# A change to a kernel

A Trainium2 kernel in raw Bass. Each change is traced through the code before it is run; then its result is given, and at the end why.

## The inputs

From the reference program:

~~~python
kernel_name = 'mk_conv_attn_hybrid_d2_conv_nhwc128_r4_942bb1'
~~~

The reference program's inputs, by name, type and shape:

~~~text
x: float32 [16, 56, 56, 32]
L0_conv_norm1_g: float32 [32]
L0_conv_norm1_b: float32 [32]
L0_conv_qkv_w: float32 [96, 32]
L0_conv_qkv_b: float32 [96]
L0_conv_out_w: float32 [32, 32]
L0_conv_out_b: float32 [32]
L0_conv_pe_table: float32 [4, 169]
L0_conv_norm2_g: float32 [32]
L0_conv_norm2_b: float32 [32]
L0_conv_mlp_w1: float32 [128, 32]
L0_conv_mlp_b1: float32 [128]
L0_conv_mlp_w2: float32 [32, 128]
L0_conv_mlp_b2: float32 [32]
L1_attn_Wq: float32 [32, 32]
L1_attn_bq: float32 [32]
L1_attn_Wk: float32 [32, 32]
L1_attn_bk: float32 [32]
L1_attn_Wv: float32 [32, 32]
L1_attn_bv: float32 [32]
L1_ffn_gate_w: float32 [16, 32]
L1_ffn_gate_b: float32 [16]
L1_ffn_weight1: float32 [16, 33, 128]
L1_ffn_weight2: float32 [16, 129, 32]
~~~

## The kernel

This version passes the check below. Parts that the changes do not touch are left out, as marked.

~~~python
from contextlib import ExitStack
import numpy as np
import concourse.bass as bass
from concourse import mybir
F32 = mybir.dt.float32
F16 = mybir.dt.float16
ALU = mybir.AluOpType
ACT = mybir.ActivationFunctionType
AX_X = mybir.AxisListType.X
B, H, W, C = 16, 56, 56, 32
S = H * W
WS, SHIFT, NH = 7, 3, 4
HD = C // NH
HIDDEN = 4 * C
L = WS * WS
GB = 4
G = B // GB
NC = H // WS
CT = WS * W
NU = W // WS // 2
HALO = H + SHIFT
SP = W // 2
PI = S // SP
T = 128
NT = -(-S // T)
TL = S - (NT - 1) * T
KN = 448
NK = S // KN
QC = 4 * T
NQ = -(-S // QC)
E, TOP, EH = 16, 8, 128
DEPTH = 4
# ... lines 33 to 38 stand in the diff
VS_BV = VS_FOLD + 1
VS_STAGE0 = VS_BV + 2
# ... lines 41 to 47 stand in the diff
def shape_constants():
    p = np.arange(128)
    c = np.zeros((128, NCONST), np.float32)
    def put(name, value):
        at, w = CONST[name]
        c[:, at:at + w] = value
# ... lines 54 to 64 left out
    for g in range(128 // C):
        for i in range(C - 1):
# ... lines 67 to 74 stand in the diff
def conv_attention_moe(nc, a, cst_d, out):
    ctx = ExitStack()
    with ctx:
        ctx.enter_context(nc.allow_non_contiguous_dma("small weights, token rows"))
        def sb(name, shape, dt=F32):
            return ctx.enter_context(nc.sbuf_tensor(name, shape, dt))
        def sem(name):
# ... lines 82 to 87 stand in the diff
        w1f = sb("w1f", [128, GB, HIDDEN])
        w2t = sb("w2t", [128, C])
# ... lines 90 to 93 left out
        wbd = sb("wbd", [128, 3, 128])
        wsum = sb("wsum", [128, GB])
# ... lines 96 to 106 stand in the diff
        gn = sb("gn", [128, G, 4])
        bns = sb("bns", [128, NC, 6])
        mb = sb("mb", [128, 16])
        tok = sb("tok", [128, B, NT, C])
        ximg = sb("ximg", [128, G * HALO, W])
        xf = ximg[:, :, :].rearrange("p r c -> p (r c)")[:, 0:B * NT * C].rearrange(
# ... lines 113 to 115 left out
        at = [0]
        def carve(n, parts=128):
            v = arena[0:parts, at[0]:at[0] + n]
            at[0] += n
            assert at[0] <= ARENA
            return v
        xin = carve(GB * SP * C, PI).rearrange("p (b n c) -> p b n c", b=GB, c=C)
        xin2 = carve(2 * GB * SP * C, PI).rearrange("p (i n b c) -> p i n b c", i=2, b=GB, c=C)
        at[0] = 0
# ... lines 125 to 140 left out
        t1 = carve(CT)
# ... lines 142 to 162 stand in the diff
        lg = carve(S)
        pe_ = carve(S)
# ... lines 165 to 175 left out
        ps = ctx.enter_context(nc.psum_tensor("ps", [128, 8, 512], F32))
        def cv(name, parts=128, at_=0):
            o, w = CONST[name]
            return cst[at_:at_ + parts, o:o + w]
        G1, B1N, QB, KB, VB, OB, G2, B2N, M2B, M1B = range(10)
# ... lines 181 to 184 left out
        s_clear = sem("cleared")
        s_vec = sem("setup_vector_steps")
# ... lines 187 to 189 left out
        s_xt = sem("input_transposed")
        s_xorder = sem("input_ordered")
        s_xe = sem("input_evacuated")
        s_gsd = sem("groupnorm_std")
        s_clear2 = sem("attention_cleared")
        s_pow = sem("pow_steps")
        conv = {n: sem("conv_" + n) for n in (
# ... lines 197 to 205 stand in the diff
        block = ctx.enter_context(nc.Block())
# ... lines 207 to 209 left out
        def col(v):
            return v.rearrange("(n o) -> n o", o=1)
        def image(g, row, rows):
            return ximg[:, bass.ds(g * HALO + row, rows), :]
        def tile_rows(t):
            return T if t < NT - 1 else TL
        def chunk_tiles(c):
            return range(4 * c, min(4 * c + 4, NT))
# ... lines 218 to 227 left out
        NSTEP = len(steps2)
# ... lines 229 to 238 left out
        out_at = [x + LAG + 1 for x in last_of]
# ... lines 240 to 274 stand in the diff
            for rows, bank, k, n in blocks:
                for m in range(bank, bank + k):
# ... lines 277 to 282 left out
        def score_no(w):
            return w + 1 - sum(v < w for v in row_unit.values())
        def place_of(w, last):
# ... lines 286 to 292 stand in the diff
            count = [0]
            def load(dst, src):
                sp.dma_start(dst, src).then_inc(s_w, 16)
                count[0] += 1
            def load_input(g):
                if g:
                    sp.wait_ge(s_xorder, g)
# ... lines 300 to 309 left out
            for k, v in ((G1, a["L0_conv_norm1_g"]), (B1N, a["L0_conv_norm1_b"]), (QB, qkvb[0:C]), (KB, qkvb[C:2 * C]),
                         (VB, qkvb[2 * C:3 * C]), (OB, a["L0_conv_out_b"]), (G2, a["L0_conv_norm2_g"]),
                         (B2N, a["L0_conv_norm2_b"]), (M2B, a["L0_conv_mlp_b2"])):
                load(pv[0:C, k:k + 1], col(v))
            load_input(1)
# ... lines 315 to 325 stand in the diff
            for b in range(PB):
                load(gateb[E * b:E * (b + 1), :], col(a["L1_ffn_gate_b"]))
            sp.wait_ge(s_w, 16 * vectors)
# ... lines 329 to 334 left out
            xa_g = xa_d.rearrange("(g p) n -> g p n", g=G)
            res_g = res_d.rearrange("(g p) n -> g p n", g=G)
            with sp.Fori(0, G) as g:
                with sp.Fori(0, NC) as c:
                    it = g * NC + c
                    sp.wait_ge(conv["rt"], it + 1)
                    sp.dma_start(xa_g[bass.ds(g, 1), :, bass.ds(c * CT, CT)].rearrange("o p n -> (o p) n"), xa[:, :])\
                      .then_inc(conv["stored"], 16)
# ... lines 343 to 362 stand in the diff
            sp.dma_start(w2b, a["L1_ffn_weight2"][:, EH:EH + 1, :].rearrange("e h o -> h e o")).then_inc(moe["weights"], 16)
            for h in range(B // PB):
                sp.wait_ge(moe["add"], NT * (h + 1))
                for k in range(PB * h, PB * (h + 1)):
                    b = (k - 1) % B
                    sp.dma_start(out_d[b, 0:(NT - 1) * T, :].rearrange("(t p) c -> p t c", p=T), tok[:, k, 0:NT - 1, :])\
                      .then_inc(moe["stored"], 16)
                    sp.dma_start(out_d[b, (NT - 1) * T:S, :], tok[0:TL, k, NT - 1, :]).then_inc(moe["stored"], 16)
            sp.wait_ge(moe["stored"], 32 * B)
# ... lines 372 to 381 stand in the diff
            pool.wait_ge(s_clear, 5)
            def subtract(v, u):
# ... lines 384 to 386 left out
                pool.tensor_tensor(s3, s3, mx[0:113, i, :].rearrange("p (m o) -> p m o", o=1)
                                   .broadcast_to([113, GB * NH, L]), ALU.subtract).then_inc(conv["sub"], 1)
# ... lines 389 to 399 left out
                pool.tensor_tensor(rt[:, :], t1[:, :], xa[:, :], ALU.add).then_inc(conv["rt"], 1)
# ... lines 401 to 421 left out
            residual(G * NC - 2)
# ... lines 423 to 450 stand in the diff
                image_steps(i * 2 + 2, 0)
            image_steps(B - 1, 1)
            for x in range(LAG + 2):
# ... lines 454 to 459 stand in the diff
            tab = a["L0_conv_pe_table"].rearrange("h (y x) -> h y x", x=2 * WS - 1)
            act.wait_ge(s_clear, 2)
# ... lines 462 to 475 left out
            def square(n, k, bank, bias=None):
# ... lines 477 to 565 left out
            for j in range(GB):
                gelu(G * NC - 1, j)
# ... lines 568 to 587 stand in the diff
                act.activation(q2[p][96:97, QC * c:QC * c + n], ps[96:97, w % SB, 0:n], ACT.Copy).then_inc(att["exp"], 1)
# ... lines 589 to 597 stand in the diff
                    for w_, m, rows, n, _ in units[x]:
                        w = place_of(w_, last)
# ... lines 600 to 608 stand in the diff
                        else:
                            max_row(b, p, turn_at[x], row_unit[turn_at[x]])
# ... lines 611 to 621 stand in the diff
                image_steps(i * 2 + 1, 1)
# ... lines 623 to 648 left out
        def _(dve):
            steps = [0]
            def step(ins, wait=True):
                steps[0] += 1
                ins.then_inc(s_vec, 1)
                if wait:
                    dve.wait_ge(s_vec, steps[0])
            def bcast(v, n):
                return v.rearrange("p (o c) -> p o c", o=1).broadcast_to([v.shape[0], n, v.shape[1]])
# ... lines 658 to 684 left out
            def mask(name, n):
                return cv(name).rearrange("p (j o) -> p j o", o=1).broadcast_to([128, GB, n])
            for i in range(3):
                dve.tensor_tensor(wbd[:, i, :].rearrange("p (j c) -> p j c", j=GB), bcast(wrep[:, i, :], GB), mask("blk4", C),
                                  ALU.mult)
# ... lines 690 to 703 stand in the diff
            step(dve.tensor_scalar(wp[:, 0:256], wbd[:, 0:2, :].rearrange("p i c -> p (i c)"), pv[:, G1:G1 + 1], None,
# ... lines 705 to 708 left out
            dve.tensor_scalar(bv[:, SQM:SQM + GB], cv("blk4"), float(HD) ** -0.5, None, ALU.mult)
# ... lines 710 to 713 left out
            dve.tensor_scalar(bv[:, BQM:BQM + GB], cv("blk4"), bv[:, 16:17], None, ALU.mult)
            dve.tensor_scalar(bv[:, BKH:BKH + NH], cv("head4"), bv[:, BK:BK + 1], None, ALU.mult)
# ... lines 716 to 725 left out
            def group_norm(n):
                g, c = place(n)
                mean = gn[:, bass.ds(g, 1), 0]
                rstd = gn[:, bass.ds(g, 1), 3]
                xg3 = xg[:, :].rearrange("p (r c) -> p r c", c=W)
                src = image(g, c * WS, WS)
# ... lines 732 to 756 left out
            def values_copy(v, u):
                dve.wait_ge(conv["vprod"], v + 1)
                dve.tensor_tensor(vs[0:113, u % 2, :].rearrange("p (m a c) -> p m a c", a=2, c=C),
                                  ps[0:113, VB_, 0:2 * GB * C].rearrange("p (m a c) -> p m a c", a=1, c=C)
                                  .broadcast_to([113, 2 * GB, 2, C]),
                                  cv("vhead", 113).rearrange("p (m a c) -> p m a c", m=1, a=2)
                                  .broadcast_to([113, 2 * GB, 2, C]), ALU.mult).then_inc(conv["vcopy"], 1)
# ... lines 764 to 779 left out
                    last = dve.tensor_scalar(kz[:, h, :], ps[:, ZB, 0:CT], cv("head4")[:, h:h + 1],
                                             bv[:, BKH + h:BKH + h + 1], ALU.mult, ALU.add)
# ... lines 782 to 843 left out
            attention_norm(G * NC - 2)
# ... lines 845 to 891 stand in the diff
                dve.reciprocal(rden[0:rows, 0:k], o4[:, :, C]).then_inc(att["rden"], 1)
# ... lines 893 to 934 stand in the diff
                image_steps(i * 2 + 2, 0)
            image_steps(B - 1, 1, last=True)
            for x in range(LAG + 3):
# ... lines 938 to 945 stand in the diff
# ... lines 946 to 989 left out
        def _(pe):
            def ident(n):
                return cv("ident", n)[:, 0:n]
# ... lines 993 to 1164 left out
            for j in range(GB):
                if j == 3:
                    pe.wait_ge(ln[2]["norm"], n)
                hidden(n, j)
            mlp_out(n)
# ... lines 1170 to 1204 stand in the diff
                c, tiles, _ = steps2[x]
                n = chunk_cols(c)
                if x == first_of[c]:
                    pe.wait_ge(att["exp"], b * NUNIT + 2 + row_unit[c] if c else
                               1 if isinstance(b, int) and b == 0 else b * NUNIT + 2 + row_unit[NQ] - NUNIT)
                for w, m, rows, n, mine in units[x]:
                    k = place_of(w, last_image)
                    bank, done = turn(k, 1 if isinstance(b, int) and b == 0 else NUNIT, SB)
# ... lines 1213 to 1222 left out
            def key_sums(b, p, x, last_image=False):
                c, tiles, _ = steps2[x]
                n = chunk_cols(c)
                pe.wait_ge(att["exp"], 1 + b * NUNIT + place_of(units[x][-1][0], last_image) + 1)
                if x == first_of[c] and not (isinstance(b, int) and b == 0 and c == 0):
                    pe.wait_ge(att["o"], b * NQ + c)
                for t, at_ in tiles:
                    parts = 4 if t == NT - 1 and n == QC else 1
# ... lines 1231 to 1237 stand in the diff
            def out_values(b, c):
# ... lines 1239 to 1245 stand in the diff
                for c, late in chunks_at(out_at, x):
# ... lines 1247 to 1253 left out
            def image_steps(b, p, first=False, last=False):
# ... lines 1255 to 1263 stand in the diff
                    if x in turn_at and not (last and turn_at[x] == NQ):
                        c = turn_at[x]
                        bank, done = turn(row_unit[c], 1 if isinstance(b, int) and b == 0 else NUNIT, SB)
                        if c == NQ:
                            max_row(b + 1, 1 - p, 0, bank, 1 + b * NUNIT + done)
# ... lines 1269 to 1277 stand in the diff
                image_steps(i * 2 + 1, 1)
# ... lines 1279 to 1364 left out
~~~

## The check

Each version is built for the chip and then run in the instruction-level simulator with its race detector on. The run must end, and the outputs must be finite and agree with the reference within bounds. A version can fail by a data race, a semaphore race, a deadlock, NaN or inf, wrong values, a read of memory that it has not written, or a refusal by the build. The simulator fills memory that was never written with NaN and refuses most reads of bytes that still belong to an earlier tile. The race detector takes semaphore waits and drains, with what follows from them, as order. Queue order serves between TensorE's matmuls and transposes, except in the row-tile case below; on another engine it does not order a compute instruction's write after an earlier compute instruction's read, whatever the distance. It also counts as data races, when nothing orders them, two engines on one PSUM bank and 32-partition quadrant, reads included; two matmuls from different row tiles of one tiling mode into one bank and quadrant; and two Pool instructions in which different Q7 cores both read or both write the same 16 partitions, the cores being counted from each operand's start partition. A wait on an engine's compute instruction covers its earlier compute instructions. Most reads of SBUF or PSUM bytes last written under another tensor's name are refused, padding included.

## Change 1, to the kernel above

~~~diff
--- before.py
+++ after.py
@@ -33,6 +33,7 @@
 LAG = 2
 PB = 8
 NEG = -3.0e38
+FP = NK * NT
 VS_GN = 2 * G
 VS_REP = VS_GN + 2
 VS_FOLD = VS_REP + 4
@@ -41,7 +42,7 @@
 CONST = {}
 _at = 0
 for _n, _w in (("ident", 128), ("negident", 128), ("center", 128), ("mean", 128), ("vhead", 2 * C), ("blk4", GB),
-               ("head4", NH), ("blk8", PB), ("vmix", 128), ("lo_q", 1), ("lo_k", 1), ("one", 8), ("eps", 1)):
+               ("head4", NH), ("blk8", PB), ("vmix", 128), ("one", 8), ("eps", 1)):
     CONST[_n] = (_at, _w)
     _at += _w
 NCONST = _at
@@ -67,8 +68,6 @@
             mix[i, g * C + i], mix[C - 1, g * C + i] = 1, -1
         mix[C, g * C + C - 1] = 1
     put("vmix", mix)
-    put("lo_q", -(p[:, None] // C == 1).astype(np.float32))
-    put("lo_k", -(p[:, None] // C == 2).astype(np.float32))
     put("one", 1.0)
     put("eps", 1e-5)
     return c
@@ -82,6 +81,7 @@
             return ctx.enter_context(nc.semaphore(name))
         xa_d = nc.dram_tensor("xa_scratch", (B * C, S), F32, kind="Internal").ap()
         res_d = nc.dram_tensor("res_scratch", (B * C, S), F32, kind="Internal").ap()
+        qk_d = nc.dram_tensor("qk_scratch", (4, B * C, S), F16, kind="Internal").ap()
         cst = sb("cst", [128, NCONST])
         wp = sb("wp", [128, 4 * 128])
         w1t = sb("w1t", [128, HIDDEN])
@@ -96,11 +96,13 @@
         wgate = sb("wgate", [128, GB, E])
         pv = sb("pv", [128, 16])
         bv = sb("bv", [128, 17])
-        wqr = sb("wqr", [96, 3, C])
-        wkr = sb("wkr", [96, 3, C])
+        wqkraw = sb("wqkraw", [128, 2, C])
+        wqk = sb("wqk", [128, 2, 128])
+        bqk = sb("bqk", [128, 2])
+        negid = sb("negid", [128, 128], F16)
+        mq = sb("mq", [128, 8], F16)
         wvb = sb("wvb", [C + 1, C + 1])
         wvo = sb("wvo", [128, C + 1])
-        wva = sb("wva", [96, 2 * C])
         gateb = sb("gateb", [128, 1])
         relb = sb("relb", [128, NH, L])
         relr = sb("relr", [128, NH, L])
@@ -142,21 +144,24 @@
         xa = carve(CT)
         rt = carve(CT)
         at[0] = 0
-        xr = carve(S, 96)
-        q2 = [carve(S // 2).bitcast(F16) for _ in range(2)]
-        k2 = [carve(S // 2).bitcast(F16) for _ in range(2)]
-        hi = carve(2 * KN).bitcast(F16).rearrange("p (i n) -> p i n", i=4)
+        xgr = [carve(S) for _ in range(2)]
+        rgr = [carve(S) for _ in range(2)]
+        hl = carve(4 * S // 2).bitcast(F16).rearrange("p (k n) -> p k n", k=4)
+        q2 = [xgr[i][:, 0:S // 2].bitcast(F16) for i in range(2)]
+        k2 = [xgr[i][:, S // 2:S].bitcast(F16) for i in range(2)]
+        at[0] = 2 * S
         pk = carve(DEPTH * 2 * QC).rearrange("p (i n) -> p i n", i=DEPTH)
-        vf = [carve(NT * C).rearrange("p (t n) -> p t n", t=NT) for _ in range(2)]
         ua = carve(QC)
-        res = [carve(NT * C).rearrange("p (t c) -> p t c", t=NT) for _ in range(2)]
-        mxp = carve(5 * 8).rearrange("p (t n) -> p t n", t=5)
-        mq = carve(8)
         rden = carve(8)
         oa = carve(2 * 4 * C).rearrange("p (i t c) -> p i t c", i=2, t=4)
         lnc = carve(NT * C).rearrange("p (t c) -> p t c", t=NT)
+        assert at[0] <= 4 * S
+        at[0] = 4 * S
         lnq = carve(NT * C).rearrange("p (t c) -> p t c", t=NT)
+        at[0] = 6 * S
+        vf = [carve(NT * C).rearrange("p (t n) -> p t n", t=NT) for _ in range(2)]
         lnv = carve(5 * NT).rearrange("p (i t) -> p i t", i=5)
+        mxp = carve(2 * (FP + 1)).rearrange("p (i n) -> p i n", i=2)
         half = sb("half", [128, NT])
         at[0] = 0
         xft = carve(S)
@@ -197,9 +202,10 @@
             "xg", "qk", "qz", "kz", "score", "vprod", "bias", "max", "sub", "exp", "sum", "rsum", "prob", "ptrans", "pcopy_a",
             "pcopy_b", "vcopy", "av", "oc", "hid", "gelu", "y", "t1", "rt", "stored")}
         ln = [{n: sem(f"norm{k + 1}_{n}") for n in ("center", "square", "var", "std", "rstd", "norm")} for k in range(3)]
+        prep = {n: sem("prep_" + n) for n in ("load0", "load1", "proj", "hi", "lo", "xt", "xcopy", "rt", "rcopy", "ones", "stored_a", "stored_b")}
         att = {n: sem("attn_" + n) for n in (
-            "load", "prod", "hi", "vprod", "vcopy", "score1", "maxall", "mrow", "score2", "exp",
-            "av", "acopy", "out", "rden", "o", "tok", "ln", "ss", "xf", "ring")}
+            "load0", "load1", "score1", "ring", "maxall", "mrow", "score2", "exp",
+            "av", "acopy", "out", "rden", "o", "tok", "sum", "mean", "diff", "square", "ss", "var", "xf")}
         moe = {n: sem("moe_" + n) for n in (
             "xft", "xftc_v", "xftc_a", "logit", "logitc", "top", "exp", "mk", "mt", "mtc_v", "mtc_a", "pool", "poolc",
             "hid", "gelu", "out", "outc", "outt", "bdo", "scat", "add", "weights", "stored")}
@@ -240,35 +246,30 @@
         over_at = [x + LAG + 2 for x in last_of]
         def chunks_at(when, x):
             return [(c, 0) for c in range(NQ) if when[c] == x] + [(c, 1) for c in range(NQ) if when[c] == x + NSTEP]
-        NV = -(-NT // 7)
-        FP = NK * NT
-        AHEAD = 5 * NK
-        EARLY = 14
-        lead = [("proj", n) for n in range(2 * NK)] + [("value", n) for n in range(NV)] + \
-               [("max", k) for k in range(AHEAD)]
-        jobs = [(0, "max", k) for k in range(AHEAD, FP)]
-        fresh = [x for x in lead if x[0] != "max"]
-        for i, x in enumerate(fresh):
-            jobs.insert(EARLY + (FP - AHEAD - EARLY) * i // len(fresh) + i, (1, *x))
-        jobs += [(1, "max", k) for k in range(AHEAD)]
+        NP = -(-FP // 2)
+        AHEAD = 18
+        assert NP % 2 == 0 and AHEAD % 2 == 0 and NK * 4 % 2 == 0
+        jobs = [(0, u) for u in range(AHEAD, NP)] + [(1, u) for u in range(AHEAD)]
         NJ = len(jobs)
+        def pair_units(u):
+            return range(2 * u, min(2 * u + 2, FP))
+        def last_pair(c):
+            return (min(NK * 4 * (c + 1), FP) - 1) // 2
         def jobs_until(x):
             return min(NJ, NJ * (x + 1) // (NSTEP - 2))
         def jobs_at(x, last):
             part = range(jobs_until(x - 1) if x else 0, jobs_until(x))
-            if last:
-                return [(sum(1 - y[0] for y in jobs[:j]), *jobs[j]) for j in part if not jobs[j][0]]
-            return [(j, *jobs[j]) for j in part]
-        JB = (4, 5, 3, 7)
+            return [(j, *jobs[j]) for j in part if not (last and jobs[j][0])]
+        MB = 4
         def turn(j, total, banks):
             m = j % banks
             return m, (j - banks + 1 if j >= banks else -((total - 1 - m) % banks))
         turn_at, TURN = {}, 1
         for c in range(1, NQ + 1):
-            need = jobs.index((0, "max", min(NK * 4 * (c + 1), FP) - 1) if c < NQ else (1, "max", NK * 4 - 1)) + 1
+            need = jobs.index((0, last_pair(c)) if c < NQ else (1, last_pair(0))) + 1
             turn_at[min(x for x in range(NSTEP) if jobs_until(x) >= need) + TURN] = c
         assert all(x <= (first_of + [NSTEP])[c] - 1 for x, c in turn_at.items()) and len(turn_at) == NQ
-        SB = 3
+        SB, AVB = 3, 3
         units, row_unit, NUNIT = [], {}, 0
         for x, (c, tiles, blocks) in enumerate(steps2):
             units.append([])
@@ -286,7 +287,7 @@
             return w - int(last and w > row_unit[NQ])
         LN_AT = 24
         NX = -(-NT // 4)
-        weights = 5 + 2 + 9 + GB - 1 + 1 + 12 + 2 + PB
+        weights = 5 + 2 + 9 + GB - 1 + 1 + 4 * GB + 2 + PB
         @block.sync
         def _(sp):
             sp.dma_start(cst[:, :], cst_d).then_inc(s_cst, 16)
@@ -315,11 +316,11 @@
             vectors = count[0]
             load(pv[:, M1B:M1B + 1], col(a["L0_conv_mlp_b1"]))
             sp.wait_ge(s_clear, 2)
-            for r in range(3):
-                load(wqr[0:C, r, :], a["L1_attn_Wq"])
-                load(wqr[C:C + 1, r, :], a["L1_attn_bq"].rearrange("(o n) -> o n", o=1))
-                load(wkr[0:C, r, :], a["L1_attn_Wk"])
-                load(wkr[C:C + 1, r, :], a["L1_attn_bk"].rearrange("(o n) -> o n", o=1))
+            for j in range(GB):
+                load(wqkraw[C * j:C * (j + 1), 0, :], a["L1_attn_Wq"])
+                load(wqkraw[C * j:C * (j + 1), 1, :], a["L1_attn_Wk"])
+                load(bqk[C * j:C * (j + 1), 0:1], col(a["L1_attn_bq"]))
+                load(bqk[C * j:C * (j + 1), 1:2], col(a["L1_attn_bk"]))
             load_input(2)
             load(wvb[0:C, 0:C], a["L1_attn_Wv"])
             load(wvb[C:C + 1, 0:C], a["L1_attn_bv"].rearrange("(o n) -> o n", o=1))
@@ -343,20 +344,48 @@
                     sp.dma_start(res_g[bass.ds(g, 1), :, bass.ds(c * CT, CT)].rearrange("o p n -> (o p) n"), rt[:, :])\
                       .then_inc(conv["stored"], 16)
             sp.wait_ge(conv["stored"], 32 * G * NC)
-            xa_b = xa_d.rearrange("(b p) n -> b p n", b=B)
-            res_b = res_d.rearrange("(b p) n -> b p n", b=B)
+            def load_group(g):
+                sp.dma_start(xgr[g % 2], xa_g[g]).then_inc(prep[f"load{g % 2}"], 16)
+                sp.dma_start(rgr[g % 2], res_g[g]).then_inc(prep[f"load{g % 2}"], 16)
+            qk_g = qk_d.rearrange("k (g p) n -> k g p n", g=G)
+            qk_b = qk_d.rearrange("k (b p) n -> k b p n", b=B)
+            load_group(0)
+            load_group(1)
+            def load_image(b, p, first=False):
+                for k, rows in ((0, 0), (1, C), (0, 2 * C)):
+                    src = qk_b[k, b] if isinstance(b, int) else qk_b[k, bass.ds(b, 1)].rearrange("o p n -> (o p) n")
+                    sp.dma_start(q2[p][rows:rows + C, :], src).then_inc(att[f"load{p}"], 16)
+                for k, rows in ((2, 0), (2, C), (3, 2 * C)):
+                    src = qk_b[k, b] if isinstance(b, int) else qk_b[k, bass.ds(b, 1)].rearrange("o p n -> (o p) n")
+                    sp.dma_start(k2[p][rows:rows + C, :], src).then_inc(att[f"load{p}"], 16)
+                v = xf[:, :, b, :] if isinstance(b, int) else xf[:, :, bass.ds(b, 1), :].rearrange("p t o c -> p (t o) c")
+                sp.dma_start(vf[p], v).then_inc(att[f"load{p}"], 16)
+            for g in range(G):
+                for a_, z, done in ((0, 4, "stored_a"), (4, NK, "stored_b")):
+                    sp.wait_ge(prep["hi"], 2 * (NK * g + z))
+                    sp.wait_ge(prep["lo"], 2 * (NK * g + z))
+                    for k in range(4):
+                        sp.dma_start(qk_g[k, g, :, KN * a_:KN * z], hl[:, k, KN * a_:KN * z]).then_inc(prep[done], 16)
+                sp.wait_ge(prep["xt"], NK * (g + 1))
+                sp.wait_ge(prep["rt"], NK * (g + 1))
+                if g < G - 2:
+                    load_group(g + 2)
+                if g == G - 2:
+                    sp.wait_ge(prep["stored_a"], 64)
+                    sp.wait_ge(prep["stored_b"], 64)
+                    sp.wait_ge(prep["xcopy"], NK)
+                    sp.wait_ge(prep["ones"], 3)
+                    load_image(0, 0)
             sp.wait_ge(s_clear2, 1)
-            def load_image(b):
-                if isinstance(b, int):
-                    xa_i, res_i = xa_b[b], res_b[b]
-                else:
-                    xa_i, res_i = (v[bass.ds(b, 1)].rearrange("o p n -> (o p) n") for v in (xa_b, res_b))
-                sp.dma_start(xr[0:C, :], xa_i).then_inc(att["load"], 16)
-                sp.dma_start(xr[2 * C:3 * C, :], res_i).then_inc(att["load"], 16)
-            load_image(0)
-            with sp.Fori(1, B) as b:
-                sp.wait_ge(att["vprod"], b * NV)
-                load_image(b)
+            load_image(1, 1)
+            sp.wait_ge(prep["stored_a"], 64 * G)
+            sp.wait_ge(prep["stored_b"], 64 * G)
+            sp.wait_ge(prep["xcopy"], NK * G)
+            with sp.Fori(1, B // 2) as i:
+                sp.wait_ge(att["av"], (i * 2 - 1) * NSTEP)
+                load_image(i * 2, 0)
+                sp.wait_ge(att["av"], i * 2 * NSTEP)
+                load_image(i * 2 + 1, 1)
             sp.wait_ge(att["xf"], B + 1)
             sp.dma_start(w1e, a["L1_ffn_weight1"].rearrange("e d h -> d e h")).then_inc(moe["weights"], 16)
             sp.dma_start(w2e, a["L1_ffn_weight2"][:, 0:EH, :].rearrange("e h o -> h e o")).then_inc(moe["weights"], 16)
@@ -372,10 +401,7 @@
         @block.gpsimd
         def _(pool):
             pool.memset(relr[:, :, :], 0.0).then_inc(s_clear, 1)
-            pool.memset(wva[:, :], 0.0)
-            pool.memset(wvb[:, :], 0.0)
-            pool.memset(wqr[:, :, :], 0.0)
-            pool.memset(wkr[:, :, :], 0.0).then_inc(s_clear, 1)
+            pool.memset(wvb[:, :], 0.0).then_inc(s_clear, 1)
             pool.memset(half[:, :], -0.5).then_inc(s_clear, 1)
             pool.memset(tok[:, 0, :, :], 0.0).then_inc(s_clear, 1)
             pool.memset(tok[:, 1:B, NT - 1, :], 0.0).then_inc(s_clear, 1)
@@ -423,28 +449,51 @@
             residual(G * NC - 1)
             def slot(b):
                 return 0 if isinstance(b, int) and b == B - 1 else b + 1
+            pool.wait_ge(conv["t1"], G * NC)
+            pool.memset(xf[:, 0:NT - 1, :, C - 1:C], 1.0).then_inc(prep["ones"], 1)
+            pool.wait_ge(prep["ones"], 1)
+            pool.memset(xf[0:TL, NT - 1, :, C - 1:C], 1.0).then_inc(prep["ones"], 1)
+            pool.wait_ge(prep["ones"], 2)
+            pool.memset(xf[TL:T, NT - 1, :, :], 0.0).then_inc(prep["ones"], 1)
+            pool.wait_ge(prep["ones"], 3)
+            pool.wait_ge(prep["stored_a"], 64 * G)
+            pool.wait_ge(prep["stored_b"], 64 * G)
             def tokens(b, p, c):
                 k, rows = len(chunk_tiles(c)), tile_rows(4 * c)
                 i = (NQ * p + c) % 2
+                t = tok[0:rows, bass.ds(slot(b), 1), 4 * c:4 * c + k, :].rearrange("p o t c -> p (o t) c")
+                if c == 0 and isinstance(b, int) and b == 0:
+                    pool.wait_ge(prep["rcopy"], NK * G)
                 pool.wait_ge(att["o"], b * NQ + c + 1)
-                pool.tensor_tensor(tok[0:rows, bass.ds(slot(b), 1), 4 * c:4 * c + k, :].rearrange("p o t c -> p (o t) c"),
-                                   oa[0:rows, i, 0:k, :], res[p][0:rows, 4 * c:4 * c + k, :], ALU.add)\
-                    .then_inc(att["tok"], 1)
-            def normalize_slot(b):
+                pool.tensor_tensor(t, oa[0:rows, i, 0:k, :], t, ALU.add).then_inc(att["tok"], 1)
+            def per_tile(v):
+                return v.rearrange("p (t o) -> p t o", o=1).broadcast_to([128, NT, C])
+            def center_slot(b):
                 k = 0 if isinstance(b, int) and b == B else b
-                pool.wait_ge(att["ln"], b * 5 + 5)
+                pool.wait_ge(att["mean"], b + 1)
+                pool.tensor_tensor(lnv[:, 4, 0:1], lnv[:, 1, 0:1], half[:, 0:1], ALU.mult)
+                tb = tok[:, bass.ds(k, 1), :, :].rearrange("p o t c -> p (o t) c")
+                pool.tensor_tensor(lnc[:, :, :], tb, per_tile(lnv[:, 1, :]), ALU.subtract).then_inc(att["diff"], 1)
+                pool.wait_ge(att["diff"], b + 1)
+                pool.tensor_tensor(lnq[:, :, :], lnc[:, :, :], lnc[:, :, :], ALU.mult).then_inc(att["square"], 1)
+            def normalize_slot(b, p=None):
+                k = 0 if isinstance(b, int) and b == B else b
+                pool.wait_ge(att["var"], b + 1)
                 pool.tensor_tensor(lnv[:, 4, :], lnv[:, 3, :], half[:, :], ALU.pow).then_inc(s_pow, 1)
+                if p is not None:
+                    pool.wait_ge(att[f"load{p}"], b * 56 + 112 - 56 * p)
                 pool.wait_ge(s_pow, b + 1)
                 pool.tensor_tensor(xf[:, :, bass.ds(k, 1), :].rearrange("p t o c -> p (t o) c"), lnc[:, :, :],
-                                   lnv[:, 4, :].rearrange("p (t o) -> p t o", o=1).broadcast_to([128, NT, C]),
-                                   ALU.mult).then_inc(att["xf"], 1)
+                                   per_tile(lnv[:, 4, :]), ALU.mult).then_inc(att["xf"], 1)
             def image_steps(b, p, first=False):
                 for x in range(NSTEP):
                     for c, late in chunks_at(out_at, x):
                         if not (late and first):
                             tokens(b - late, (p + late) % 2, c)
+                    if x == LN_AT + 2:
+                        center_slot(b)
                     if x == LN_AT + 12:
-                        normalize_slot(b)
+                        normalize_slot(b, p)
             image_steps(0, 0, first=True)
             with pool.Fori(0, B // 2 - 1) as i:
                 image_steps(i * 2 + 1, 1)
@@ -454,6 +503,7 @@
                 for c, late in chunks_at(out_at, x):
                     if late:
                         tokens(B - 1, 1, c)
+            center_slot(B)
             normalize_slot(B)
         @block.scalar
         def _(act):
@@ -568,20 +618,25 @@
             log_and_exp()
             square(G * NC - 1, 2, YB)
             root(G * NC - 1, 2)
-            def split_or_copy(b, kind, n, j):
-                bank = JB[j % len(JB)]
-                if kind == "proj":
-                    act.wait_ge(att["prod"], b * (2 * NK) + n + 1)
-                    act.activation(hi[0:96, n % 4, :], ps[0:96, bank, 0:KN], ACT.Copy).then_inc(att["hi"], 1)
-                elif kind == "value":
-                    p = par(b)
-                    act.wait_ge(att["vprod"], b * NV + n + 1)
-                    k = min(7, NT - 7 * n)
-                    if n == NV - 1:
-                        k -= 1
-                        act.activation(vf[p][0:TL, NT - 1, :], ps[0:TL, bank, 2 * C * k:2 * C * k + C], ACT.Copy)
-                    src = ps[:, bank, 0:2 * C * k].rearrange("p (t n) -> p t n", n=2 * C)
-                    act.activation(vf[p][:, 7 * n:7 * n + k, :], src[:, :, 0:C], ACT.Copy).then_inc(att["vcopy"], 1)
+            def high_part(g, n, i):
+                j = 4 * (NK * g + n) + 2 * i
+                act.wait_ge(prep["proj"], 2 * (NK * g + n) + i + 1)
+                if g:
+                    act.wait_ge(prep["stored_a" if n < 4 else "stored_b"], 64 * g)
+                act.activation(hl[:, 2 * i, KN * n:KN * n + KN], ps[:, j % 8, 0:KN], ACT.Identity, bias=bqk[:, i:i + 1])\
+                   .then_inc(prep["hi"], 1)
+            def values_copy(g, n):
+                j = 4 * (NK * g + n) + 1
+                k, rows = len(chunk_tiles(n)), tile_rows(4 * n)
+                act.wait_ge(prep["xt"], NK * g + n + 1)
+                act.activation(xf[0:rows, 4 * n:4 * n + k, GB * g:GB * (g + 1), 0:C - 1],
+                               ps[0:rows, j % 8, 0:128 * k].rearrange("p (t b c) -> p t b c", b=GB, c=C)[:, :, :, 0:C - 1],
+                               ACT.Copy).then_inc(prep["xcopy"], 1)
+            for g in range(G):
+                for n in range(NK):
+                    high_part(g, n, 0)
+                    values_copy(g, n)
+                    high_part(g, n, 1)
             def max_row(b, p, c, w):
                 n = chunk_cols(c)
                 act.wait_ge(att["mrow"], b * NQ + c + 1)
@@ -589,9 +644,8 @@
             def sums_copy(b, c):
                 n = chunk_cols(c)
                 act.wait_ge(att["av"], b * NSTEP + last_of[c] + 1)
-                act.activation(ua[:, 0:n], ps[:, 6, 0:n], ACT.Copy).then_inc(att["acopy"], 1)
+                act.activation(ua[:, 0:n], ps[:, AVB, 0:n], ACT.Copy).then_inc(att["acopy"], 1)
             def image_steps(b, p, first=False, last=False):
-                par_of[0] = p
                 for x in range(NSTEP):
                     if x >= DEPTH or not first:
                         act.wait_ge(att["av"], b * NSTEP + x - DEPTH + 1)
@@ -600,9 +654,6 @@
                         act.wait_ge(att["score2"], b * (NUNIT - NQ) + score_no(w_))
                         act.activation(pk[0:rows, x % DEPTH, QC * m:QC * m + n], ps[0:rows, w % SB, 0:n], ACT.Exp,
                                        scale=float(C) ** -0.5).then_inc(att["exp"], 1)
-                    for j, ahead, kind, n in jobs_at(x, last):
-                        if kind != "max":
-                            split_or_copy(b + ahead, kind, n, j)
                     if x in turn_at and not (last and turn_at[x] == NQ):
                         if turn_at[x] == NQ:
                             max_row(b + 1, 1 - p, 0, row_unit[NQ])
@@ -611,11 +662,6 @@
                     for c, late in chunks_at(summed_at, x):
                         if not (late and first):
                             sums_copy(b - late, c)
-            par_of = [1]
-            def par(b):
-                return 1 - par_of[0]
-            for j, (kind, n) in enumerate(lead):
-                split_or_copy(0, kind, n, j)
             max_row(0, 0, 0, 0)
             image_steps(0, 0, first=True)
             with act.Fori(0, B // 2 - 1) as i:
@@ -690,14 +736,17 @@
             dve.tensor_tensor(wp[:, 256:384].rearrange("p (j c) -> p j c", j=GB), bcast(wrep[:, 3, :], GB), mask("blk4", C),
                               ALU.mult)
             dve.tensor_tensor(wgate[:, :, :], bcast(wrep[:, 4, 0:E], GB), mask("blk4", E), ALU.mult)
+            for i in range(2):
+                dve.tensor_tensor(wqk[:, i, :].rearrange("p (j c) -> p j c", j=GB), bcast(wqkraw[:, i, :], GB),
+                                  mask("blk4", C), ALU.mult)
+            dve.tensor_copy(negid[:, :], cv("negident"))
             for j in range(GB):
-                dve.tensor_scalar(w1f[:, j, :], w1t[:, :], pv[:, G2:G2 + 1], cv("blk4")[:, j:j + 1], ALU.mult, ALU.mult)
-            dve.tensor_copy(wva[0:C, 0:C - 1], cv("ident", C)[:, 0:C - 1])
-            step(dve.tensor_copy(wva[64:96, C:2 * C], cv("ident", 32, 64)[:, 64:96]))
+                last = dve.tensor_scalar(w1f[:, j, :], w1t[:, :], pv[:, G2:G2 + 1], cv("blk4")[:, j:j + 1], ALU.mult,
+                                         ALU.mult)
+            step(last)
             wo = wp[:, 256:384].rearrange("p (j c) -> p j c", j=GB)
             dve.tensor_reduce(wsum[:, :], wo, AX_X, ALU.add)
-            dve.memset(wvb[C:C + 1, C:C + 1], 1.0)
-            step(dve.memset(wva[C:C + 1, C - 1:C], 1.0))
+            step(dve.memset(wvb[C:C + 1, C:C + 1], 1.0))
             dve.scalar_tensor_tensor(wo, wsum[:, :].rearrange("p (j o) -> p j o", o=1).broadcast_to([128, GB, C]),
                                      -1.0 / C, wo, ALU.mult, ALU.add)
             dve.tensor_scalar(wp[:, 384:512], wbd[:, 2, :], pv[:, G1:G1 + 1], None, ALU.mult)
@@ -845,47 +894,52 @@
             normalize(G * NC - 1, 1, XB, xn2[:, :])
             skip_connection(G * NC - 1)
             attention_norm(G * NC - 1)
-            dve.wait_ge(conv["stored"], 32 * G * NC)
-            dve.memset(xr[32:64, :], 0.0).then_inc(s_vec, 1)
-            dve.wait_ge(s_vec, VS_STAGE0 + 1)
-            dve.memset(xr[32:33, :], 1.0)
+            def low_part(g, n, i):
+                j = 4 * (NK * g + n) + 2 * i
+                dve.wait_ge(prep["hi"], 2 * (NK * g + n) + i + 1)
+                if g:
+                    dve.wait_ge(prep["stored_a" if n < 4 else "stored_b"], 64 * g)
+                dve.scalar_tensor_tensor(hl[:, 2 * i + 1, KN * n:KN * n + KN], ps[:, j % 8, 0:KN], bqk[:, i:i + 1],
+                                         hl[:, 2 * i, KN * n:KN * n + KN], ALU.add, ALU.subtract).then_inc(prep["lo"], 1)
+            def residual_copy(g, n):
+                j = 4 * (NK * g + n) + 3
+                k, rows = len(chunk_tiles(n)), tile_rows(4 * n)
+                dve.wait_ge(prep["rt"], NK * g + n + 1)
+                src = ps[0:rows, j % 8, 0:128 * k].rearrange("p (t b c) -> p b t c", b=GB, c=C)
+                if g < G - 1:
+                    dve.tensor_copy(tok[0:rows, GB * g + 1:GB * (g + 1) + 1, 4 * n:4 * n + k, :], src)\
+                       .then_inc(prep["rcopy"], 1)
+                else:
+                    dve.tensor_copy(tok[0:rows, GB * g + 1:B, 4 * n:4 * n + k, :], src[:, 0:GB - 1])
+                    dve.tensor_copy(tok[0:rows, 0:1, 4 * n:4 * n + k, :], src[:, GB - 1:GB]).then_inc(prep["rcopy"], 1)
+            for g in range(G):
+                for n in range(NK):
+                    low_part(g, n, 0)
+                    low_part(g, n, 1)
+                    residual_copy(g, n)
             for p in range(2):
-                dve.memset(vf[p][:, NT - 1, :], 0.0)
                 last = dve.memset(k2[p][96:97, :], 1.0)
             last.then_inc(s_clear2, 1)
-            def consume(b, p, kind, n, j, done):
-                bank = JB[j % len(JB)]
-                if kind == "proj":
-                    dst, m = (q2[p], "lo_q") if n < NK else (k2[p], "lo_k")
-                    cols = slice(KN * (n % NK), KN * (n % NK) + KN)
-                    dve.wait_ge(att["hi"], b * (2 * NK) + n + 1)
-                    dve.scalar_tensor_tensor(dst[0:96, cols], hi[0:96, n % 4, :], cv(m, 96), ps[0:96, bank, 0:KN],
-                                             ALU.mult, ALU.add).then_inc(att["ring"], 1)
-                elif kind == "value":
-                    dve.wait_ge(att["vcopy"], b * NV + n + 1)
-                    k = min(7, NT - 7 * n)
-                    if n == NV - 1:
-                        k -= 1
-                        dve.tensor_copy(res[p][0:TL, NT - 1, :], ps[0:TL, bank, 2 * C * k + C:2 * C * (k + 1)])
-                    dve.tensor_copy(res[p][:, 7 * n:7 * n + k, :],
-                                    ps[:, bank, 0:2 * C * k].rearrange("p (t n) -> p t n", n=2 * C)[:, :, C:2 * C])\
-                       .then_inc(att["ring"], 1)
-                else:
-                    t, m = n // NK, n % NK
-                    c = t // 4
-                    rows, i = tile_rows(t), t % 4
-                    dve.wait_ge(att["score1"], b * FP + n + 1)
-                    dve.tensor_reduce(mxp[0:rows, t % 5, m:m + 1], ps[0:rows, bank, 0:KN], AX_X, ALU.max)\
-                       .then_inc(att["ring"], 1)
-                    if m == NK - 1:
-                        dve.wait_ge(att["ring"], done)
-                        at_ = 4 * ((NQ * p + c) % 2) + i
-                        dve.tensor_reduce(mq[0:rows, at_:at_ + 1], mxp[0:rows, t % 5, 0:NK], AX_X, ALU.max)\
-                           .then_inc(att["maxall"], 1)
+            def consume(b, p, u, j, done):
+                mine = pair_units(u)
+                t, k, at_ = mine[0] // NK, len(mine), MB + 2 * (j % 2)
+                rows = tile_rows(t)
+                assert tile_rows(mine[-1] // NK) == rows
+                dve.wait_ge(att["score1"], done)
+                dve.tensor_reduce(mxp[0:rows, p, 2 * u:2 * u + k], ps[0:rows, at_:at_ + k, 0:KN], AX_X, ALU.max)\
+                   .then_inc(att["ring"], 1)
+                c = mine[-1] // (4 * NK)
+                if u == last_pair(c):
+                    k, rows = len(chunk_tiles(c)), tile_rows(4 * c)
+                    dve.wait_ge(att["ring"], done)
+                    at_ = 4 * ((NQ * p + c) % 2)
+                    dve.tensor_reduce(mq[0:rows, at_:at_ + k],
+                                      mxp[0:rows, p, 4 * NK * c:4 * NK * c + NK * k].rearrange("p (t m) -> p t m", m=NK),
+                                      AX_X, ALU.max).then_inc(att["maxall"], 1)
             def weighted(b, p, c):
                 k, rows = len(chunk_tiles(c)), tile_rows(4 * c)
                 i = (NQ * p + c) % 2
-                o4 = ps[0:rows, 6, 0:(C + 1) * k].rearrange("p (t n) -> p t n", n=C + 1)
+                o4 = ps[0:rows, AVB, 0:(C + 1) * k].rearrange("p (t n) -> p t n", n=C + 1)
                 dve.wait_ge(att["out"], b * NQ + c + 1)
                 if not (isinstance(b, int) and b == 0 and c < 2):
                     dve.wait_ge(att["tok"], b * NQ + c - 1)
@@ -893,42 +947,39 @@
                 dve.wait_ge(att["rden"], b * NQ + c + 1)
                 rd = rden[0:rows, 0:k].rearrange("p (t o) -> p t o", o=1).broadcast_to([rows, k, C])
                 dve.tensor_tensor(oa[0:rows, i, 0:k, :], o4[:, :, 0:C], rd, ALU.mult).then_inc(att["o"], 1)
-            def center_slot(b, part):
+            def sum_slot(b):
                 k = 0 if isinstance(b, int) and b == B else b
                 tb = tok[:, bass.ds(k, 1), :, :].rearrange("p o t c -> p (o t) c")
-                if part == 0:
-                    if not (isinstance(b, int) and b == 0):
-                        dve.wait_ge(att["tok"], b * NQ)
-                        dve.wait_ge(att["xf"], b)
-                    dve.tensor_reduce(lnv[:, 0, :], tb, AX_X, ALU.add).then_inc(att["ln"], 1)
-                elif part == 1:
-                    dve.wait_ge(att["ln"], b * 5 + 1)
-                    dve.tensor_scalar(lnv[:, 1, :], lnv[:, 0, :], 1.0 / C, None, ALU.mult).then_inc(att["ln"], 1)
-                elif part == 2:
-                    dve.wait_ge(att["ln"], b * 5 + 2)
-                    dve.tensor_tensor(lnc[:, :, :], tb, lnv[:, 1, :].rearrange("p (t o) -> p t o", o=1)
-                                      .broadcast_to([128, NT, C]), ALU.subtract).then_inc(att["ln"], 1)
-                elif part == 3:
-                    dve.wait_ge(att["ln"], b * 5 + 3)
-                    dve.tensor_tensor(lnq[:, :, :], lnc[:, :, :], lnc[:, :, :], ALU.mult).then_inc(att["ln"], 1)
-                elif part == 4:
-                    dve.wait_ge(att["ln"], b * 5 + 4)
-                    dve.tensor_reduce(lnv[:, 2, :], lnq[:, :, :], AX_X, ALU.add).then_inc(att["ss"], 1)
-                else:
-                    dve.wait_ge(att["ss"], b + 1)
-                    dve.tensor_scalar(lnv[:, 3, :], lnv[:, 2, :], 1.0 / C, 1e-5, ALU.mult, ALU.add)\
-                       .then_inc(att["ln"], 1)
+                if not (isinstance(b, int) and b == 0):
+                    dve.wait_ge(att["tok"], b * NQ)
+                    dve.wait_ge(att["xf"], b)
+                dve.tensor_reduce(lnv[:, 0, :], tb, AX_X, ALU.add).then_inc(att["sum"], 1)
+            def mean_slot(b):
+                dve.wait_ge(att["sum"], b + 1)
+                dve.tensor_scalar(lnv[:, 1, :], lnv[:, 0, :], 1.0 / C, None, ALU.mult).then_inc(att["mean"], 1)
+            def square_sum(b):
+                dve.wait_ge(att["square"], b + 1)
+                dve.tensor_reduce(lnv[:, 2, :], lnq[:, :, :], AX_X, ALU.add).then_inc(att["ss"], 1)
+            def variance_slot(b):
+                dve.wait_ge(att["ss"], b + 1)
+                dve.tensor_scalar(lnv[:, 3, :], lnv[:, 2, :], 1.0 / C, 1e-5, ALU.mult, ALU.add).then_inc(att["var"], 1)
             def image_steps(b, p, first=False, last=False):
                 for x in range(NSTEP):
                     for c, late in chunks_at(over_at, x):
                         if not (late and first):
                             weighted(b - late, (p + late) % 2, c)
-                    for j, ahead, kind, n in jobs_at(x, last):
-                        consume(b + ahead, (p + ahead) % 2, kind, n, j, b * NJ + len(lead) + j + 1)
-                    if LN_AT <= x < LN_AT + 12 and (x - LN_AT) % 2 == 0:
-                        center_slot(b, (x - LN_AT) // 2)
-            for j, (kind, n) in enumerate(lead):
-                consume(0, 0, kind, n, j, j + 1)
+                    for j, ahead, u in jobs_at(x, last):
+                        consume(b + ahead, (p + ahead) % 2, u, j, b * NJ + AHEAD + j + 1)
+                    if x == LN_AT:
+                        sum_slot(b)
+                    if x == LN_AT + 1:
+                        mean_slot(b)
+                    if x == LN_AT + 8:
+                        square_sum(b)
+                    if x == LN_AT + 9:
+                        variance_slot(b)
+            for u in range(AHEAD):
+                consume(0, 0, u, u, u + 1)
             image_steps(0, 0, first=True)
             with dve.Fori(0, B // 2 - 1) as i:
                 image_steps(i * 2 + 1, 1)
@@ -938,8 +989,10 @@
                 for c, late in chunks_at(over_at, x):
                     if late:
                         weighted(B - 1, 1, c)
-            for part in range(6):
-                center_slot(B, part)
+            sum_slot(B)
+            mean_slot(B)
+            square_sum(B)
+            variance_slot(B)
             dve.wait_ge(att["xf"], B + 1)
             dve.memset(pooled[C:C + 1, :, :], 1.0)
             mstep = [0]
@@ -1170,35 +1223,25 @@
             center_sum(n)
             variance(n, 2)
             pe.wait_ge(ln[2]["norm"], G * NC)
-            def produce(b, p, kind, n, j, done):
-                bank = JB[j % len(JB)]
+            def produce(b, p, u, j, done):
                 if not (isinstance(done, int) and done <= 0):
                     pe.wait_ge(att["ring"], done)
-                if kind == "proj":
-                    if n == 0:
-                        pe.wait_ge(att["load"], b * 32 + 32)
-                    w = wqr if n < NK else wkr
-                    pe.matmul(ps[0:96, bank, 0:KN], w[:, :, :].rearrange("p r c -> p (r c)"),
-                              xr[:, KN * (n % NK):KN * (n % NK) + KN], start=True, stop=True).then_inc(att["prod"], 1)
-                elif kind == "value":
-                    for t in range(7 * n, min(7 * n + 7, NT)):
-                        rows = tile_rows(t)
-                        last = pe.matmul(ps[0:rows, bank, 2 * C * (t % 7):2 * C * (t % 7 + 1)], xr[:, T * t:T * t + rows],
-                                         wva[:, :], start=True, stop=True)
-                    last.then_inc(att["vprod"], 1)
-                else:
+                if u == 0:
+                    pe.wait_ge(att[f"load{p}"], b * 56 + 112 - 56 * p)
+                for n in pair_units(u):
                     t, m = n // NK, n % NK
                     rows = tile_rows(t)
-                    pe.matmul(ps[0:rows, bank, 0:KN], q2[p][0:96, T * t:T * t + rows], k2[p][0:96, KN * m:KN * m + KN],
-                              start=True, stop=True).then_inc(att["score1"], 1)
+                    last = pe.matmul(ps[0:rows, MB + 2 * (j % 2) + n % 2, 0:KN], q2[p][0:96, T * t:T * t + rows],
+                                     k2[p][0:96, KN * m:KN * m + KN], start=True, stop=True)
+                last.then_inc(att["score1"], 1)
             def max_row(b, p, c, w, done=0):
-                pe.wait_ge(att["maxall"], b * NT + chunk_tiles(c)[-1] + 1)
+                pe.wait_ge(att["maxall"], b * NQ + c + 1)
                 if not (isinstance(done, int) and done <= 0):
                     pe.wait_ge(att["exp"], done)
                 for t in chunk_tiles(c):
                     rows, i = tile_rows(t), t % 4
                     at_ = 4 * ((NQ * p + c) % 2) + i
-                    last = pe.matmul(ps[96:97, w % SB, T * i:T * i + rows], mq[:, at_:at_ + 1], cv("negident")[:, 0:rows],
+                    last = pe.matmul(ps[96:97, w % SB, T * i:T * i + rows], mq[:, at_:at_ + 1], negid[:, 0:rows],
                                      start=True, stop=True)
                 last.then_inc(att["mrow"], 1)
             def second_pass(b, p, x, last_image):
@@ -1231,7 +1274,7 @@
                     w = n // parts
                     for h in range(parts):
                         g = h if parts > 1 else t % 4
-                        last = pe.matmul(ps[C * g:C * (g + 1), 6, w * h:w * h + w], vf[p][:, t, :],
+                        last = pe.matmul(ps[C * g:C * (g + 1), AVB, w * h:w * h + w], vf[p][:, t, :],
                                          pk[:, x % DEPTH, at_ + w * h:at_ + w * h + w],
                                          start=(t < 4), stop=(t >= NT - 4), skip_group_check=True)
                 last.then_inc(att["av"], 1)
@@ -1239,7 +1282,7 @@
                 pe.wait_ge(att["acopy"], b * NQ + c + 1)
                 for q in chunk_tiles(c):
                     rows, i = tile_rows(q), q % 4
-                    last = pe.matmul(ps[0:rows, 6, (C + 1) * i:(C + 1) * (i + 1)], ua[:, T * i:T * i + rows], wvo[:, :],
+                    last = pe.matmul(ps[0:rows, AVB, (C + 1) * i:(C + 1) * (i + 1)], ua[:, T * i:T * i + rows], wvo[:, :],
                                      start=True, stop=True)
                 last.then_inc(att["out"], 1)
             def step_rest(b, p, x, first, last):
@@ -1255,9 +1298,8 @@
                 for x in range(NSTEP):
                     scores = second_pass(b, p, x, last)
                     next(scores)
-                    for j, ahead, kind, n in jobs_at(x, last):
-                        done = turn(j, len(lead) if isinstance(b, int) and b == 0 else NJ, len(JB))[1]
-                        produce(b + ahead, (p + ahead) % 2, kind, n, j, b * NJ + len(lead) + done)
+                    for j, ahead, u in jobs_at(x, last):
+                        produce(b + ahead, (p + ahead) % 2, u, j, b * NJ + AHEAD + j - 1)
                         next(scores, None)
                     for _ in scores:
                         pass
@@ -1269,9 +1311,39 @@
                         else:
                             max_row(b, p, c, bank, 1 + b * NUNIT + done)
                     step_rest(b, p, x, first, last)
+            def free_bank(j):
+                if j < 8:
+                    return
+                n, i = divmod(j - 8, 4)
+                if i == 1:
+                    pe.wait_ge(prep["xcopy"], n + 1)
+                elif i == 3:
+                    pe.wait_ge(prep["rcopy"], n + 1)
+                else:
+                    pe.wait_ge(prep["lo"], 2 * n + i // 2 + 1)
+            def project_group(g, n, i):
+                j = 4 * (NK * g + n) + 2 * i
+                free_bank(j)
+                pe.matmul(ps[:, j % 8, 0:KN], wqk[:, i, :], xgr[g % 2][:, KN * n:KN * n + KN], start=True, stop=True)\
+                  .then_inc(prep["proj"], 1)
+            def tokens_of(src, g, n, i, done):
+                j = 4 * (NK * g + n) + i
+                free_bank(j)
+                for t in chunk_tiles(n):
+                    rows = tile_rows(t)
+                    last = pe.transpose(ps[0:rows, j % 8, T * (t % 4):T * (t % 4) + 128], src[:, T * t:T * t + rows], ident(128))
+                last.then_inc(done, 1)
+            for g in range(G):
+                pe.wait_ge(prep[f"load{g % 2}"], 32 * (g // 2 + 1))
+                for n in range(NK):
+                    project_group(g, n, 0)
+                    tokens_of(xgr[g % 2], g, n, 1, prep["xt"])
+                    project_group(g, n, 1)
+                    tokens_of(rgr[g % 2], g, n, 3, prep["rt"])
             pe.wait_ge(s_clear2, 1)
-            for j, (kind, n) in enumerate(lead):
-                produce(0, 0, kind, n, j, j - len(JB) + 1)
+            pe.wait_ge(prep["xcopy"], NK * G)
+            for u in range(AHEAD):
+                produce(0, 0, u, u, u - 1)
             max_row(0, 0, 0, 0)
             image_steps(0, 0, first=True)
             with pe.Fori(0, B // 2 - 1) as i:
~~~

### Trace

1. Hunks in order.
- Constants: `FP` = 7·25 = 175 becomes global; `lo_q`/`lo_k` go.
- Buffers: `qk_d` (DRAM, F16) is new. `wqkraw`, `wqk`, `bqk`, `negid`, `mq` replace `wqr`, `wkr`, `wva`.
- Arena: `xgr`, `rgr`, `hl`; `q2`/`k2` alias `xgr`; `pk`..`lnc` alias `rgr`; `lnq` aliases `hl`; `vf`, `lnv`, `mxp` sit at 6S.
- Semaphores: `prep`, per-parity `load0/1`, new norm semaphores.
- Schedule: pair jobs; banks 0-2 scores, 3 AV, 4-7 maxima.
- SP: group loads, stores to `qk_d`, image loads.
- Pool: fewer memsets, ones/zero fill of `xf`, in-place `tok` add, centring and squaring.
- ACT: `high_part`, `values_copy`.
- DVE: setup, `low_part`, `residual_copy`, paired `consume`, split norm.
- PE: projection and transposes by group, paired score1, F16 `max_row`.

2. Setup counts. `weights` replaces 12 by 4·GB = 16, and the new loop issues 4 loads for each of 4 blocks. Pool increments `s_clear` at `relr`, `wvb`, `half` and the two `tok` memsets, which makes 5, as `pool.wait_ge(s_clear, 5)` needs. DVE still calls `step` twice in the edited part, so the VS_ constants hold. The DVE wait on the weight loads lies in left-out lines; nothing printed contradicts it.

3. Arena arithmetic. The tail from 2S is `pk` 4096 + `ua` 512 + `rden` 8 + `oa` 256 + `lnc` 800 = 5672 ≤ 6272, so the new assertion holds. The top is 18816 + 1600 + 125 + 352 = 20893 floats, against 20149 before. ARENA is not printed, so this sum cannot be closed. All views share one tensor, so no read crosses names.

4. Do the group loads race? `load_group(0)` follows `conv["stored"]` at its full count, which follows every `rt`. Group g+2 is loaded after `xt` and `rt` reach 7(g+1); the last `rt` transpose follows both projections on PE, and a wait on it covers them. PE waits `load{g%2}` at 32 then 64, and the second pair is issued only after PE consumed the first. No two loads share an ambiguous count.

5. Prep banks. j = 4(7g+n)+i, bank j%8. For j=8, `free_bank` gives n=0, i=0 and waits `lo` ≥ 1; that `lo` waited for `hi`, so both readers are done. j=9 waits `xcopy` ≥ 1, j=10 `lo` ≥ 2, j=11 `rcopy` ≥ 1. The last, j=111, gives divmod(103,4) = (25,3), `rcopy` ≥ 26, the previous user. ACT and DVE never read one bank together, since `low_part` waits `hi`.

6. `hl` reuse. For g=1, n=0 ACT and DVE wait `stored_a` ≥ 64. Could group 1's stores help fill that count? They are issued only after `hi` ≥ 22, which itself needs group 0's 64. Half b works likewise. `lnq` overwrites `hl` only after Pool's waits for 64·G on both.

7. Image loads. At g=2 SP has waited `rt` ≥ 21, so `xgr[0]` is free for image 0; row 96 is untouched by DMA. `xcopy` ≥ 7 and `ones` ≥ 3 cover `xf` slot 0. Image 1 goes to `xgr[1]` after `s_clear2`, whose memset follows `residual_copy(3,6)` and hence `rt` = 28. Image 2 waits `av` ≥ NSTEP and image 3 ≥ 2·NSTEP, the ends of images 0 and 1. Seven DMAs give 112: PE's formula gives 112 for b=0 and b=1, 224 for b=2 and b=3.

8. Values. `q2` is (hi, lo, hi) and `k2` is (hi, hi, lo), giving three product terms. The bias joins both halves. `xf` channel 31 is 1 and rows 64-127 of tile 24 are zero, replacing what `wva` and the `vf` memset did. Residuals go to slots 4g+1..4g+4, with image 15 in slot 0, matching `slot`.

9. Slot 0 now holds image 15's residual when `sum_slot(0)` reads it, and `normalize_slot(0)` overwrites `xf` slot 0. Is image 0's value data lost? Pool first waits `load0` ≥ 112, so `vf[0]` has been filled. For b=2 it waits 224. Slot 0 is normalised again at the end from the true result, so the early output is only a dummy.

10. DVE reads its own `rcopy` writes in `sum_slot(0)` with no direct wait. The Trainium skill's Vector page warns that such a read can be stale without a semaphore. The order here goes through others: the `s_clear2` memset follows the copies, PE waits it, and `consume` waits PE's `score1`. Pool's in-place add waits `rcopy` ≥ 28.

11. Pool norm chain. The small multiply writes `lnv[:, 4, 0:1]`; the later `pow` rewrites it after `att["diff"]`, incremented by a later Pool instruction, and that wait covers the first. The previous image's reads are ordered by `xf` → `sum` → `mean`. The `xf[TL:T...]` memset starts at partition 64, so its cores differ from its neighbours'; waits at `ones` 2 and 3 surround it. Steps 24, 25, 26, 32, 33, 36 form a forward chain between DVE and Pool, with no cycle.

12. Paired maxima. NP = 88, jobs = 70+18 = 88. Job j has ring count b·88+18+j+1; PE waits b·88+18+j−1, exactly the user two back of the same bank pair. AHEAD and 88 are even, so parity carries over. u=84 starts tile 24 (n=168), so row counts never mix; u=87 holds one unit. `last_pair` gives 13, 27, ..., 87. The `ring` wait precedes the second reduction. On the last image the removed jobs are the final 18, so indices stay valid.

13. `mq` columns alternate by (7p+c)%2; chunk c+2's last pair is 28 jobs after chunk c's (18 for c+2 = 6 or next-image boundaries still leave PE's `max_row(c)` earlier), and DVE waits that `score1`. Correction: from chunk 5 to the next image's chunk 0 the gap is jobs 65 to 83, still behind chunk 5's turn. For chunk 6, rows 64-127 were written by an even chunk before, and `negid` is zero there. Is F16 legal? Both matmul operands are F16; DVE writes F16 to SBUF; max is not accumulation.

14. Bank handover. PE waits `s_clear2` and `xcopy` ≥ 28 before the lead, so all DVE and ACT readers of the eight banks are done. AVB=3 replaces 6 in all four users and lies outside 0-2 and 4-7. The `turn_at` assertion depends on `steps2`, left out; chunk 1 needs 10 of 88 jobs and chunk 5 needs 66, which fits about 13 steps a chunk.

15. Weighing. No fault follows from the printed lines. The riskiest access is the overwrite of an `xf` slot still serving as a value source, closed by `pool.wait_ge(att[f"load{p}"], b * 56 + 112 - 56 * p)`. What stays open is the arena size and the unseen setup waits. The forecast is a pass.

Verdict before the run: it passes the check (chance of passing: 75 in 100).

### Result

The version passed the check. It also gave the right result on a Trainium2 chip.

## Why change 1 passed

A near version failed with a semaphore race:

~~~text
SemaphoreRace: PE (I-8441) waits for semaphore $157 prep_load >= 32, which can be met by SP (I-142) (incremented it to 16), SP (I-143) (incremented it to 32) and also by SP (I-144) (incremented it to 48), SP (I-145) (incremented it to 64): on hardware the wait may pass after either.
~~~

From that version to this one (the hunks that bear on the fault; 10 others are left out):

~~~diff
--- before.py
+++ after.py
@@ -201,7 +203,7 @@
             "pcopy_b", "vcopy", "av", "oc", "hid", "gelu", "y", "t1", "rt", "stored")}
         ln = [{n: sem(f"norm{k + 1}_{n}") for n in ("center", "square", "var", "std", "rstd", "norm")} for k in range(3)]
-        prep = {n: sem("prep_" + n) for n in ("load", "proj", "hi", "lo", "xt", "xcopy", "rt", "rcopy", "ones", "stored")}
+        prep = {n: sem("prep_" + n) for n in ("load0", "load1", "proj", "hi", "lo", "xt", "xcopy", "rt", "rcopy", "ones", "stored_a", "stored_b")}
         att = {n: sem("attn_" + n) for n in (
-            "load", "score1", "ring", "maxall", "mrow", "score2", "exp",
+            "load0", "load1", "score1", "ring", "maxall", "mrow", "score2", "exp",
             "av", "acopy", "out", "rden", "o", "tok", "sum", "mean", "diff", "square", "ss", "var", "xf")}
         moe = {n: sem("moe_" + n) for n in (
@@ -344,6 +346,6 @@
             sp.wait_ge(conv["stored"], 32 * G * NC)
             def load_group(g):
-                sp.dma_start(xgr[g % 2], xa_g[g]).then_inc(prep["load"], 16)
-                sp.dma_start(rgr[g % 2], res_g[g]).then_inc(prep["load"], 16)
+                sp.dma_start(xgr[g % 2], xa_g[g]).then_inc(prep[f"load{g % 2}"], 16)
+                sp.dma_start(rgr[g % 2], res_g[g]).then_inc(prep[f"load{g % 2}"], 16)
             qk_g = qk_d.rearrange("k (g p) n -> k g p n", g=G)
             qk_b = qk_d.rearrange("k (b p) n -> k b p n", b=B)
@@ -1328,5 +1335,5 @@
                 last.then_inc(done, 1)
             for g in range(G):
-                pe.wait_ge(prep["load"], 32 * (g + 1))
+                pe.wait_ge(prep[f"load{g % 2}"], 32 * (g // 2 + 1))
                 for n in range(NK):
                     project_group(g, n, 0)
~~~

The near version broke at the start of the group loads. SP issues `load_group(0)` and `load_group(1)` with no wait between them, so four DMAs are in flight at once. In the near version all four incremented `prep["load"]`, and PE waited for `32 * (g + 1)`.

The message shows PE waiting for `prep_load >= 32` while SP's I-142 to I-145 raise it to 16, 32, 48 and 64. I-142 and I-143 are likely group 0's loads, I-144 and I-145 group 1's. Group 1's increments could satisfy the wait before `xgr[0]` or `rgr[0]` had landed.

Here `load_group` increments `prep[f"load{g % 2}"]` and PE waits `32 * (g // 2 + 1)`, so the first 32 on `load0` needs both of group 0's DMAs in full. Group 2 raises `load0` again only after `sp.wait_ge(prep["xt"], NK * (g + 1))` and the matching `rt` wait at g=0. PE reaches those counts only after its wait for 32, so no later increment can stand in.

The message decides the near case. The Trainium skill's DMA page states the rule behind it: DMAs in flight that share a semaphore can fill each other's count, so each in-flight slot needs its own.

The trace in hindsight. The forecast was right. Step 4 decided the point on which the near version failed: 32 then 64 on each parity's semaphore, with "the second pair is issued only after PE consumed the first". Step 15 ranked the `xf` overwrite as riskier, but step 4 had closed the real risk.



Step 3 left the arena open at 20893 floats because ARENA is not printed; step 2 left the DVE wait on weights open, and step 14's "about 13 steps a chunk" rested on the left-out `steps2`. Step 13's order of `max_row(c)` before the reuse of `mq` rests on that schedule too. The build and the passing run settle these for this version.

To carry over. When a change prefetches into two buffers, check whether loads for both can be in flight on one semaphore. If they can, and nothing else shows the waiting engine that the first buffer's loads have landed, a wait for the first buffer's count can be met by the second buffer's loads, as here; a semaphore for each buffer cures this when its next load is issued only after that wait has passed or after the loads that the wait counts have completed.
